# Per-expert tile counts at run time: TensorEngine work of the mixture-of-experts stage placed in branches selected by a count of routed tokens

A Trainium2 kernel in raw Bass, reviewed for correctness before it was run.

## The reference

~~~python
import numpy as np
import jax
import jax.numpy as jnp
def _softmax(x, axis=-1):
    return jax.nn.softmax(x, axis=axis)
def _gelu(x):
    return jax.nn.gelu(x, approximate=True)
def _silu(x):
    return jax.nn.silu(x)
def _sigmoid(x):
    return jax.nn.sigmoid(x)
def _layernorm(x, axis=-1, eps=1e-05):
    m = jnp.mean(x, axis=axis, keepdims=True)
    v = jnp.var(x, axis=axis, keepdims=True)
    return (x - m) / jnp.sqrt(v + eps)
def _scatter_add(tgt, idx, src, axis=0):
    return tgt.at[idx].add(src)
def _segment_sum(src, seg, n):
    return jax.ops.segment_sum(src, seg, n)
kernel_name = 'mk_flamingo_gated_d1_seqx_r2_73bf45'
def setup_inputs(seed: int=0):
    np.random.seed(seed)
    _w = jnp.asarray
    def _rec_inputs():
        import jax
        import jax.numpy as jnp
        _rk = jax.random.key(seed)
        x = 7.22e-05 + 1 * jax.random.normal(jax.random.fold_in(_rk, 1), (2, 2048, 512), jnp.float32)
        _lenS = 2048 - jax.random.randint(jax.random.fold_in(_rk, 7), (2,), 0, max(1, 2048 // 4) + 1, jnp.int32)
        _lenS2 = 77 - jax.random.randint(jax.random.fold_in(_rk, 8), (2,), 0, max(1, 77 // 4) + 1, jnp.int32)
        _ctx_768P = jax.random.normal(jax.random.fold_in(_rk, 11), (2, 16, 384), jnp.float32)
        _ctx_768c = jax.random.dirichlet(jax.random.fold_in(_rk, 511), 0.3 * jnp.ones((16,), jnp.float32), (2, 77))
        _ctx_768t = jnp.einsum('bsk,bkd->bsd', _ctx_768c, _ctx_768P)
        _ctx_768t = _ctx_768t * jax.lax.rsqrt(jnp.mean(jnp.square(_ctx_768t)) + 1e-12) * 0.953939
        ctx_768 = -0.000191848 + 0.999787 * (_ctx_768t + 0.3 * jax.random.normal(jax.random.fold_in(_rk, 611), (2, 77, 384), jnp.float32))
        _g = jax.random.normal(jax.random.fold_in(_rk, 9001), (2, 1), jnp.float32)
        _g = jnp.sign(_g) * jnp.maximum(jnp.abs(_g), 1.0) + (_g == 0) * 1.0
        g_xattn = _g[0]
        g_ffn = _g[1]
        return (x, ctx_768, g_xattn, g_ffn)
    x, ctx_768, g_xattn, g_ffn = _rec_inputs()
    def _L0_xattn_setup():
        import jax, jax.numpy as jnp
        import numpy as np
        NUM_HEADS = 16
        CLAMP = 10000.0
        key = jax.random.key(seed)
        ks = jax.random.split(key, 8)
        B, Nq, Nkv, Cq, Ckv = (4, 1024, 1024, 512, 384)
        s_q = 1.0 / np.sqrt(Cq)
        s_kv = 1.0 / np.sqrt(Ckv)
        return {'query': jax.random.normal(ks[0], (B, Nq, Cq), jnp.float32), 'key_value': jax.random.normal(ks[1], (B, Nkv, Ckv), jnp.float32), 'Wq': jax.random.normal(ks[2], (Cq, Cq), jnp.float32) * s_q, 'bq': jnp.zeros((Cq,), jnp.float32), 'Wk': jax.random.normal(ks[3], (Ckv, Cq), jnp.float32) * s_kv, 'bk': jnp.zeros((Cq,), jnp.float32), 'Wv': jax.random.normal(ks[4], (Ckv, Cq), jnp.float32) * s_kv, 'bv': jnp.zeros((Cq,), jnp.float32), 'Wo': jax.random.normal(ks[5], (Cq, Cq), jnp.float32) * s_q, 'bo': jnp.zeros((Cq,), jnp.float32)}
    _L0_xattn_all = _L0_xattn_setup()
    _L0_xattn_in = {k: v for k, v in _L0_xattn_all.items() if k in ('Wq', 'bq', 'Wk', 'bk', 'Wv', 'bv', 'Wo', 'bo')}
    del _L0_xattn_all
    def _L0_ffn_setup():
        import math
        import jax, jax.numpy as jnp
        import numpy as np
        NUM_EXPERTS = 16
        TOP_K = 2
        CAPACITY_FACTOR = 1.25
        key = jax.random.key(seed)
        k1, k2, k3, k4 = jax.random.split(key, 4)
        d, dff, E = (512, 2048, NUM_EXPERTS)
        x = jax.random.normal(k1, (4, 1024, d), dtype=jnp.float32)
        router_w = jax.random.normal(k2, (E, d), dtype=jnp.float32) * d ** (-0.5)
        router_b = jnp.zeros((E,), dtype=jnp.float32)
        w1 = jax.random.normal(k3, (E, d, dff), dtype=jnp.float32) * 0.02
        b1 = jnp.zeros((E, dff), dtype=jnp.float32)
        w2 = jax.random.normal(k4, (E, dff, d), dtype=jnp.float32) * 0.02
        b2 = jnp.zeros((E, d), dtype=jnp.float32)
        return {'x': x, 'router_w': router_w, 'router_b': router_b, 'w1': w1, 'b1': b1, 'w2': w2, 'b2': b2}
    _L0_ffn_all = _L0_ffn_setup()
    _L0_ffn_in = {k: v for k, v in _L0_ffn_all.items() if k in ('router_w', 'router_b', 'w1', 'b1', 'w2', 'b2')}
    del _L0_ffn_all
    return {'x': x, 'ctx_768': ctx_768, 'g_xattn': g_xattn, 'g_ffn': g_ffn, 'L0_xattn_Wq': _L0_xattn_in['Wq'], 'L0_xattn_bq': _L0_xattn_in['bq'], 'L0_xattn_Wk': _L0_xattn_in['Wk'], 'L0_xattn_bk': _L0_xattn_in['bk'], 'L0_xattn_Wv': _L0_xattn_in['Wv'], 'L0_xattn_bv': _L0_xattn_in['bv'], 'L0_xattn_Wo': _L0_xattn_in['Wo'], 'L0_xattn_bo': _L0_xattn_in['bo'], 'L0_ffn_router_w': _L0_ffn_in['router_w'], 'L0_ffn_router_b': _L0_ffn_in['router_b'], 'L0_ffn_w1': _L0_ffn_in['w1'], 'L0_ffn_b1': _L0_ffn_in['b1'], 'L0_ffn_w2': _L0_ffn_in['w2'], 'L0_ffn_b2': _L0_ffn_in['b2']}
def reference(x, ctx_768, g_xattn, g_ffn, L0_xattn_Wq, L0_xattn_bq, L0_xattn_Wk, L0_xattn_bk, L0_xattn_Wv, L0_xattn_bv, L0_xattn_Wo, L0_xattn_bo, L0_ffn_router_w, L0_ffn_router_b, L0_ffn_w1, L0_ffn_b1, L0_ffn_w2, L0_ffn_b2):
    import jax
    import jax.numpy as jnp
    def _L0_xattn_ref(query, key_value, Wq, bq, Wk, bk, Wv, bv, Wo, bo):
        import jax, jax.numpy as jnp
        import numpy as np
        NUM_HEADS = 16
        CLAMP = 10000.0
        B, Nq, Cq = query.shape
        Nkv = key_value.shape[1]
        H = NUM_HEADS
        D = Cq // H
        scale = D ** (-0.5)
        q = (query @ Wq + bq).reshape(B, Nq, H, D).transpose(0, 2, 1, 3)
        k = (key_value @ Wk + bk).reshape(B, Nkv, H, D).transpose(0, 2, 1, 3)
        v = (key_value @ Wv + bv).reshape(B, Nkv, H, D).transpose(0, 2, 1, 3)
        attn = jnp.einsum('bhqd,bhkd->bhqk', q, k) * scale
        attn = jnp.clip(attn, -CLAMP, CLAMP)
        attn = jax.nn.softmax(attn, axis=-1)
        attn = jnp.where(jnp.any(jnp.isnan(attn)), jnp.asarray(1.0 / Nkv, attn.dtype), attn)
        x = jnp.einsum('bhqk,bhkd->bqhd', attn, v).reshape(B, Nq, Cq)
        return x @ Wo + bo
    def _L0_ffn_ref(x, router_w, router_b, w1, b1, w2, b2):
        import math
        import jax, jax.numpy as jnp
        import numpy as np
        NUM_EXPERTS = 16
        TOP_K = 2
        CAPACITY_FACTOR = 1.25
        E, k = (NUM_EXPERTS, TOP_K)
        B, S, d = x.shape
        tokens = B * S
        capacity = max(1, int(math.ceil(CAPACITY_FACTOR * tokens * k / E)))
        x2d = x.reshape(tokens, d)
        logits = x2d @ router_w.T + router_b
        vals, idx = jax.lax.top_k(logits, k)
        gates = jax.nn.softmax(vals, axis=-1)
        flat_e = idx.reshape(-1)
        oh = (flat_e[:, None] == jnp.arange(E)[None, :]).astype(jnp.int32)
        pos = jnp.take_along_axis(jnp.cumsum(oh, axis=0) - 1, flat_e[:, None], axis=1)[:, 0]
        kept = pos < capacity
        kept2 = kept.reshape(tokens, k)
        denom = jnp.sum(gates * kept2, axis=-1, keepdims=True)
        gates = jnp.where(kept2, gates / (denom + 1e-09), 0.0)
        slot = flat_e * capacity + pos
        slot_safe = jnp.where(kept, slot, E * capacity)
        x_rep = jnp.repeat(x2d, k, axis=0)
        buf = jnp.zeros((E * capacity + 1, d), x.dtype).at[slot_safe].set(x_rep)
        packed = buf[:E * capacity].reshape(E, capacity, d)
        h = jax.nn.gelu(jnp.einsum('ecd,edf->ecf', packed, w1) + b1[:, None, :], approximate=False)
        expert_out = jnp.einsum('ecf,efd->ecd', h, w2) + b2[:, None, :]
        eflat = expert_out.reshape(E * capacity, d)
        gathered = eflat[jnp.clip(slot, 0, E * capacity - 1)]
        w = (gates.reshape(-1) * kept.astype(x.dtype))[:, None]
        out = (gathered * w).reshape(tokens, k, d).sum(axis=1)
        return out.reshape(B, S, d)
    x = x + jnp.tanh(g_xattn[0]) * _L0_xattn_ref(_layernorm(x, axis=-1), ctx_768, L0_xattn_Wq, L0_xattn_bq, L0_xattn_Wk, L0_xattn_bk, L0_xattn_Wv, L0_xattn_bv, L0_xattn_Wo, L0_xattn_bo)
    x = x + jnp.tanh(g_ffn[0]) * _L0_ffn_ref(_layernorm(x, axis=-1), L0_ffn_router_w, L0_ffn_router_b, L0_ffn_w1, L0_ffn_b1, L0_ffn_w2, L0_ffn_b2)
    return x
_drawn_inputs = setup_inputs
def setup_inputs(seed=0):
    import zlib
    import numpy as np
    out = dict(_drawn_inputs(seed))
    spreads = {'L0_xattn_bq': (0.0, 0.1),
     'L0_xattn_bk': (0.0, 0.1),
     'L0_xattn_bv': (0.0, 0.1),
     'L0_xattn_bo': (0.0, 0.1),
     'L0_ffn_router_b': (0.0, 0.1),
     'L0_ffn_b1': (0.0, 0.1),
     'L0_ffn_b2': (0.0, 0.1)}
    factors = {}
    for name, (base, spread) in spreads.items():
        noise = np.random.default_rng([zlib.crc32(name.encode()), seed]).standard_normal(out[name].shape)
        drawn = base * np.exp(spread * noise) if base else spread * noise
        out[name] = jnp.asarray(drawn.astype(out[name].dtype))
    for name, factor in factors.items():
        out[name] = (out[name] * factor).astype(out[name].dtype)
    return out
~~~

## The kernel before

This version passed the check below.

Parts that the change does not touch are left out, as marked.

~~~python
from contextlib import ExitStack
import concourse.bass as bass
from concourse import mybir
ALU = mybir.AluOpType
ACT = mybir.ActivationFunctionType
AX = mybir.AxisListType
F32 = mybir.dt.float32
F32R = mybir.dt.float32r
BF16 = mybir.dt.bfloat16
I32 = mybir.dt.int32
P = 128
BANK = 512
class Sem:
    def __init__(self, nc, ctx, name):
        self.sem = ctx.enter_context(nc.semaphore(name))
        self.value = 0
    def up(self, ins, by=1):
        ins.then_inc(self.sem, by)
        self.value += by
        return (self, self.value)
    def dma(self, ins):
        return self.up(ins, 16)
class Buf:
    def __init__(self, ap):
        self.ap = ap
        self.ready = ()
        self.free = ()
def moe_block_kernel(nc, x, ctx_in, g_xattn, g_ffn, Wq, bq, Wk, bk, Wv, bv, Wo, bo,
                     router_w, router_b, w1, b1, w2, b2, out):
    NB, SEQ, D = x.shape
    NKV, CK = ctx_in.shape[1:]
    E, _, FF = w1.shape
    H = 16
    DH = D // H
    TOK = NB * SEQ
    TOPK = 2
    CAP = -(-5 * TOK * TOPK // (4 * E))
    CLAMP = 10000.0
    SCALE = float(DH) ** -0.5
    EPS = 1e-5
    KD = D // P
    KC = CK // P
    NG = D // P
    HG = P // DH
    SUP = BANK
    TPS = SUP // P
    NS = TOK // SUP
    SPB = SEQ // SUP
    KEYS = H * NKV
    NCH = -(-KEYS // P)
    GK = HG * NKV
    HH = H // 2
    NF = FF // P
    ST = CAP // P
    HALF = CAP // 2
    CF = BANK // P
    NC = NF // CF
    NROW = E * ST
    FAR = 1.0e6
    assert CAP % P == 0 and HALF <= BANK and KEYS <= NCH * P and NROW <= P and GK <= BANK
    pairs = [[c for c in range(NCH) if c * P < (g + 1) * GK and (c + 1) * P > g * GK] for g in range(NG)]
    pair_at = {}
    for g in range(NG):
        for c in pairs[g]:
            pair_at[c, g] = len(pair_at)
    pe, act, dve, pool, sp = nc.tensor, nc.scalar, nc.vector, nc.gpsimd, nc.sync
    x_rows = x.rearrange("b s d -> (b s) d")
    out_rows = out.rearrange("b s d -> (b s) d")
    x_sup = x_rows.rearrange("(s t p) d -> s p t d", p=P, t=TPS)
    out_sup = out_rows.rearrange("(s t p) d -> s p t d", p=P, t=TPS)
    normed = nc.dram_tensor("normed_rows", (TOK, D), F32).ap()
    normed_sup = normed.rearrange("(s t p) d -> s p t d", p=P, t=TPS)
    top = ExitStack()
    with top:
        sems = {}
        def S(name):
            if name not in sems:
                sems[name] = Sem(nc, top, name)
            return sems[name]
        seen = {}
        def wait(eng, *events):
            for event in events:
                if event is None:
                    continue
                if isinstance(event, list) or (event and not isinstance(event[0], Sem)) or event == ():
                    wait(eng, *event)
                    continue
                sem, value = event
                if seen.get((id(eng), id(sem)), 0) < value:
                    seen[id(eng), id(sem)] = value
                    eng.wait_ge(sem.sem, value)
        def sb(ctx, name, shape, dt=F32):
            return ctx.enter_context(nc.sbuf_tensor(name, shape, dt))
        ring_a = [top.enter_context(nc.psum_tensor(f"ring_a{i}", [P, BANK], F32)) for i in range(2)]
        pair = [top.enter_context(nc.psum_tensor(f"pair{i}", [P, 2, BANK], F32)) for i in range(2)]
        ring_b = [top.enter_context(nc.psum_tensor(f"ring_b{i}", [P, BANK], F32)) for i in range(2)]
        bank_a = [Buf(t) for t in ring_a]
        bank_b = [Buf(t) for t in ring_b]
        score_pair = [Buf(t) for t in pair]
        turn = {"a": 0, "b": 0, "s": 0, "m": 0}
        def take(name, banks):
            turn[name] += 1
            return banks[(turn[name] - 1) % len(banks)]
        ident = sb(top, "ident", [P, P])
        ones_f = sb(top, "ones_f", [P, P])
        tanh_g = sb(top, "tanh_g", [P, 2])
        bias_cols = sb(top, "bias_cols", [P, 2 * KD])
        b1_cols = sb(top, "b1_cols", [P, E * NF])
        router_wT = sb(top, "router_wT", [P, KD, E])
        router_b_col = sb(top, "router_b_col", [E, 1])
        bo_rows = sb(top, "bo_rows", [P, D])
        mean_v = sb(top, "mean_v", [P, NG, NB])
        nan_sums = sb(top, "nan_sums", [P, 2 * TOK // P])
        nan_total = sb(top, "nan_total", [P, 1])
        no_nan = sb(top, "no_nan", [P, 1])
        keep_mask = sb(top, "keep_mask", [P, 1], I32)
        drop_mask = sb(top, "drop_mask", [P, 1], I32)
        mean_bits = sb(top, "mean_bits", [P, NG, NB], I32)
        stats = sb(top, "stats", [P, 2, TPS, 6])
        mean_var = sb(top, "mean_var", [P, TPS, 2])
        var_eps = sb(top, "var_eps", [P, TPS])
        half_bits = sb(top, "half_bits", [P, TPS], I32)
        rstd = sb(top, "rstd", [P, TPS])
        newton = sb(top, "newton", [P, TPS])
        NSM = 4
        smax = [sb(top, f"smax{i}", [P, HH]) for i in range(NSM)]
        ssum = [sb(top, f"ssum{i}", [P, HH]) for i in range(NSM)]
        slot_token = sb(top, "slot_token", [P, NROW], I32)
        slot_gate = sb(top, "slot_gate", [P, NROW])
        lay1 = ExitStack()
        Wq_hi = sb(lay1, "Wq_hi", [P, KD, D], F32R)
        Wq_lo = sb(lay1, "Wq_lo", [P, KD, D], F32R)
        k_block = sb(lay1, "k_block", [P, NB, NG, GK])
        v_pack = sb(lay1, "v_pack", [P, NB, len(pair_at), P])
        xT_hi = Buf(sb(lay1, "xT_hi", [P, KD, SUP], F32R))
        xT_lo = Buf(sb(lay1, "xT_lo", [P, KD, SUP], F32R))
        qT = [Buf(sb(lay1, f"qT{i}", [P, NG, SUP])) for i in range(2)]
        NP = 3
        probs = [Buf(sb(lay1, f"probs{i}", [P, NCH * P])) for i in range(NP)]
        pT = [Buf(sb(lay1, f"pT{i}", [P, NCH, 2 * P])) for i in range(2)]
        lay12 = ExitStack()
        raw = ExitStack()
        Wq_raw = sb(raw, "Wq_raw", [P, KD, D])
        Wo_raw = sb(raw, "Wo_raw", [P, KD, D])
        Wk_sb = sb(raw, "Wk_sb", [P, KC, D])
        Wv_sb = sb(raw, "Wv_sb", [P, KC, D])
        ctx_sb = sb(raw, "ctx_sb", [NKV, NB, CK])
        ctxT = sb(raw, "ctxT", [P, KC, NB * NKV])
        v_sb = sb(raw, "v_sb", [NKV, NB, D])
        inv_keys = sb(raw, "inv_keys", [P, 1])
        bias_rows = sb(raw, "bias_rows", [2 * KD, P])
        b1_rows = sb(raw, "b1_rows", [P, E * NF // P, P])
        bv_row = sb(raw, "bv_row", [1, D])
        bo_row = sb(raw, "bo_row", [1, D])
# ... lines 155 to 157 left out
        attn_out = sb(lay12, "attn_out", [P, NG, TOK])
        xs = [Buf(sb(lay12, f"x_sup{i}", [P, TPS, D])) for i in range(2)]
        Wo_hi = sb(lay12, "Wo_hi", [P, KD, D], F32R)
        Wo_lo = sb(lay12, "Wo_lo", [P, KD, D], F32R)
        lay12.close()
        lay1.close()
        lay3 = top
        w_raw = [(Buf(sb(lay3, f"w1_raw{i}", [P, KD, BANK])), Buf(sb(lay3, f"w2_raw{i}", [P, CF, D])))
                 for i in range(2)]
        xg = Buf(sb(lay3, "gathered", [P, ST, D]))
        lay2 = ExitStack()
        NA = 4
        ao_hi = [Buf(sb(lay2, f"ao_hi{i}", [P, NG, P], F32R)) for i in range(NA)]
        ao_lo = [Buf(sb(lay2, f"ao_lo{i}", [P, NG, P], F32R)) for i in range(NA)]
        xn2 = [Buf(sb(lay2, f"xn2_{i}", [P, TPS, D])) for i in range(2)]
        xn2T = Buf(sb(lay2, "xn2T", [P, KD, SUP]))
        logitT = Buf(sb(lay2, "logitT", [E, SUP]))
        BT = 2 * TPS
        logits = sb(lay2, "logits", [P, BT, E])
# ... lines 177 to 180 left out
        chosen = sb(lay2, "chosen", [P, BT, E], BF16)
        taken = sb(lay2, "taken", [P, BT + 1, E], BF16)
        best = sb(lay2, "best", [P, TOPK, BT])
        best_no = sb(lay2, "best_no", [P, TOPK, BT])
# ... lines 185 to 190 left out
        gap = sb(lay2, "gap", [P, BT])
        gexp = sb(lay2, "gexp", [P, BT])
        gden = sb(lay2, "gden", [P, BT])
        gate = sb(lay2, "gate", [P, TOPK, BT])
        at_lo = [Buf(sb(lay2, f"at_lo{i}", [P, P])) for i in range(4)]
        at_hi = [Buf(sb(lay2, f"at_hi{i}", [P, 2, NROW])) for i in range(4)]
        ones_b = sb(lay2, "ones_b", [P, P], BF16)
        before = sb(lay2, "before", [P, P], BF16)
        expert_no = sb(lay2, "expert_no", [P, E])
        expert_no_far = sb(lay2, "expert_no_far", [P, E])
        token_no = sb(lay2, "token_no", [P, TOK // P])
        row_no = sb(lay2, "row_no", [P, P])
        empty = sb(lay2, "empty", [P, NROW])
        lay2.close()
        w_split = [[Buf(sb(lay3, f"{n}_{h}{i}", [P, CF, BANK], F32R)) for n in ("w1", "w2") for h in ("hi", "lo")]
                   for i in range(2)]
        xgT = [(Buf(sb(lay3, f"xgT_hi{i}", [P, KD, CAP], F32R)), Buf(sb(lay3, f"xgT_lo{i}", [P, KD, CAP], F32R)))
               for i in range(2)]
        h_full = [Buf(sb(lay3, f"h_full{i}", [P, HALF])) for i in range(3)]
        NH = 4
        h_hi = [Buf(sb(lay3, f"h_hi{i}", [P, CAP], F32R)) for i in range(NH)]
        h_lo = [Buf(sb(lay3, f"h_lo{i}", [P, CAP], F32R)) for i in range(NH)]
        b2_rows = [Buf(sb(lay3, f"b2_rows{i}", [P, D])) for i in range(2)]
        y = Buf(sb(lay3, "y", [P, ST, D]))
        def row(v):
            return v.rearrange("(a n) -> a n", a=1)
        def bc(ap, shape, dim=None):
            return ap.to_broadcast(shape)
        def load_x(s):
            b = xs[s % NS % 2]
            wait(sp, b.free)
            b.ready = S(f"load_x{s % NS % 2}").dma(sp.dma_start(b.ap[:], x_sup[s % NS]))
        S_small = S("load_small")
        for dst, src in ((ctx_sb[:], ctx_in.rearrange("b j c -> j b c")),
                         (bias_rows[0:KD, :], bq.rearrange("(k p) -> k p", p=P)),
                         (bias_rows[KD:2 * KD, :], bk.rearrange("(k p) -> k p", p=P)),
                         (bv_row[:], row(bv)), (bo_row[:], row(bo)),
# ... lines 228 to 239 left out
        const = S("pool_const")
        wait(pool, const.up(pool.memset(ident[:], 0.0)))
        const.up(pool.affine_select(out=ident[:], in_=ident[:], compare_op=ALU.not_equal, fill=1.0, base=0,
                                    pattern=[[-1, P]], channel_multiplier=1))
        const.up(pool.memset(inv_keys[:], 1.0 / NKV))
# ... lines 245 to 247 left out
        for b in range(NP):
            const_done = const.up(pool.memset(probs[b].ap[:, KEYS:NCH * P], 0.0))
        def late_constants():
            wait(pool, attn_done)
            wait(pool, const.up(pool.memset(before[:], 1.0)))
            const.up(pool.affine_select(out=before[:], in_=before[:], compare_op=ALU.is_gt, fill=0.0, base=0,
                                        pattern=[[1, P]], channel_multiplier=-1))
            const.up(pool.memset(ones_b[:], 1.0))
            for dst, base, pattern, rows in ((expert_no, 0, [[1, E]], 0), (expert_no_far, 100, [[1, E]], 0),
                                             (row_no, 0, [[1, P]], 0), (token_no, 1, [[P, TOK // P]], 1)):
                done = const.up(pool.iota(dst[:], pattern=pattern, base=base, channel_multiplier=rows,
                                          allow_small_or_imprecise_dtypes=True))
            return done
        wait(act, small)
        tanh_done = S("act_tanh").up(act.activation(tanh_g[:], gate_in[:], ACT.Tanh))
        def evac_copy(eng, dst, src, sem):
            if eng is act:
                return sem.up(act.activation(dst, src, ACT.Copy))
            return sem.up(eng.tensor_copy(dst, src))
        wait(pe, small, ident_done)
        setup_pe, setup_dve = S("pe_setup"), S("dve_setup")
        for b in range(NB):
            bank = take("a", bank_a)
            wait(pe, bank.free)
            for k in range(KC):
                ins = pe.transpose(bank.ap[:, k * NKV:(k + 1) * NKV], ctx_sb[:, b, k * P:(k + 1) * P],
                                   ident[0:NKV, 0:NKV])
            wait(dve, setup_pe.up(ins))
            for k in range(KC):
                ctx_turned = setup_dve.up(dve.tensor_copy(ctxT[:, k, b * NKV:(b + 1) * NKV],
                                                          bank.ap[:, k * NKV:(k + 1) * NKV]))
            bank.free = ctx_turned
        bank = take("a", bank_a)
        wait(pe, bank.free)
        pe.transpose(bank.ap[:, 0:2 * KD], bias_rows[:], ident[0:2 * KD, 0:2 * KD])
        for k in range(KD):
            pe.transpose(bank.ap[:, 16 + k * E:16 + (k + 1) * E], rw_rows[:, k * P:(k + 1) * P], ident[0:E, 0:E])
        for r in range(E * NF // P):
            ins = pe.transpose(bank.ap[:, 128 + r * P:128 + (r + 1) * P], b1_rows[:, r, :], ident[:])
        wait(dve, setup_pe.up(ins))
        setup_dve.up(dve.tensor_copy(bias_cols[:], bank.ap[:, 0:2 * KD]))
        setup_dve.up(dve.tensor_copy(router_wT[:].rearrange("p k e -> p (k e)"), bank.ap[:, 16:16 + KD * E]))
        cols_done = setup_dve.up(dve.tensor_copy(b1_cols[:], bank.ap[:, 128:128 + E * NF]))
        bank.free = cols_done
        bank = take("a", bank_a)
        wait(pe, bank.free)
        wait(dve, setup_pe.up(pe.matmul(bank.ap[:], ones_f[0:1, :], bo_row[:], start=True, stop=True)), tanh_done)
        bank.free = setup_dve.up(dve.tensor_scalar(bo_rows[:], bank.ap[:], tanh_g[:, 0:1], None, ALU.mult))
        wait(pe, wk_in, ctx_turned)
        wait(dve, cols_done, k_clear)
        for g in range(NG):
            bank = take("a", bank_a)
            wait(pe, bank.free)
            for k in range(KC):
# ... lines 302 to 304 left out
            for b in range(NB):
                for a in range(HG):
                    q = slice(a * DH, (a + 1) * DH)
                    k_done = setup_dve.up(dve.tensor_scalar(
                        k_block[q, b, g, a * NKV:(a + 1) * NKV], bank.ap[q, b * NKV:(b + 1) * NKV],
# ... lines 310 to 345 left out
        def split_wo():
# ... lines 347 to 349 left out
            return S("pool_wo").up(pool.tensor_tensor(Wo_lo[:], Wo_raw[:], Wo_hi[:], ALU.subtract))
        def chained(sem, steps):
            for emit in steps:
                wait(dve, (sem, sem.value) if sem.value else None)
                sem.up(emit())
                yield
# ... lines 356 to 387 left out
        def normalise(dst, src):
            wait(dve, (ln, ln.value))
            for t in range(TPS):
                ln.up(dve.tensor_scalar(dst[:, t, :], src[:, t, :], mean_var[:, t, 0:1], rstd[:, t:t + 1],
# ... lines 392 to 402 left out
        def turn_x(s, k):
# ... lines 404 to 408 left out
            turned = S("pe_turn_x").up(ins)
            wait(act, turned, xT_hi.free)
            hi = S("act_xT").up(act.activation(xT_hi.ap[:, k, :], bank.ap[:], ACT.Copy))
            wait(dve, turned, hi, xT_lo.free)
            lo = S("dve_xT").up(dve.tensor_tensor(xT_lo.ap[:, k, :], bank.ap[:], xT_hi.ap[:, k, :], ALU.subtract))
            bank.free = (hi, lo)
            xT_hi.ready, xT_lo.ready = hi, lo
            if k == KD - 1:
                b.free = turned
        def split_products(acc, ks, w_hi, w_lo, m_hi, m_lo, first=True, last=True):
            ins = None
            for i, k in enumerate(ks):
# ... lines 421 to 471 left out
        def normal_probs(u):
# ... lines 473 to 483 left out
            draw(1)
            wait(dve, total)
            r = n.up(dve.reciprocal(sm[:], sm[:]))
            wait(pool, r, e)
# ... lines 488 to 490 left out
        def turn_probs(tile, part):
            pr, dst = probs[tile % NP], pT[tile // 2 % 2]
            t = tile % 2
            for c0 in (range(0, 8, 4) if part == 0 else range(8, NCH, 4)):
# ... lines 495 to 500 left out
                eng = dve if c0 == 4 else act
                wait(eng, turned, dst.free)
                bank.free = evac_copy(eng, dst.ap[:, cs[0]:cs[-1] + 1, t * P:(t + 1) * P],
                                      bank.ap[:, 0:len(cs) * P].rearrange("p (c n) -> p c n", n=P),
# ... lines 505 to 507 left out
        def attend(two, g):
# ... lines 509 to 515 left out
            done = S("pe_attend").up(ins)
            wait(act, done, raw_free)
            bank.free = S("act_attn").up(act.activation(attn_out[:, g, two * 2 * P:(two + 1) * 2 * P],
                                                        bank.ap[:, 0:2 * P], ACT.Copy))
# ... lines 520 to 535 left out
        UNITS = 2 * TPS
        units = UNITS * NS
        TURN, ATTEND = 5, 9
# ... lines 539 to 563 left out
        guard = S("dve_guard")
        wait(dve, (S("act_nan"), S("act_nan").value))
        wait(pe, guard.up(dve.tensor_reduce(nan_total[:], nan_sums[:], AX.X, ALU.add)))
        bank = take("a", bank_a)
        wait(pe, bank.free)
        summed = S("pe_guard").up(pe.matmul(bank.ap[:, 0:1], ones_f[:], nan_total[:], start=True, stop=True))
        wait(dve, summed)
        wait(dve, guard.up(dve.tensor_copy(nan_total[:], bank.ap[:, 0:1])))
        bank.free = (guard, guard.value)
        wait(dve, guard.up(dve.tensor_tensor(no_nan[:], nan_total[:], nan_total[:], ALU.is_equal)))
        guard.up(dve.tensor_scalar(drop_mask[:], no_nan[:], 1.0, None, ALU.subtract))
        wait(dve, guard.up(dve.tensor_scalar(keep_mask[:], no_nan[:], -1.0, None, ALU.mult)))
        wait(dve, guard.up(dve.tensor_tensor(mean_bits[:].rearrange("p g b -> p (g b)"),
                                             mean_v[:].bitcast(I32).rearrange("p g b -> p (g b)"),
# ... lines 578 to 589 left out
        NT = TOK // P
# ... lines 591 to 596 left out
        def split_attn(v):
# ... lines 598 to 600 left out
            hi.ready = S("act_ao").up(act.activation(hi.ap[:], src, ACT.Copy))
            wait(pool, hi.ready, lo.free)
            lo.ready = S("pool_ao").up(pool.tensor_tensor(lo.ap[:], src, hi.ap[:], ALU.subtract))
        based = {}
# ... lines 605 to 609 left out
        def project_out(v):
            bank = take("a", bank_a)
            hi, lo = ao_hi[v % NA], ao_lo[v % NA]
            wait(pe, bank.free, hi.ready, lo.ready, wo_done)
            ins = split_products(bank.ap[:], range(KD), lambda k: hi.ap[:, k, :], lambda k: lo.ap[:, k, :],
                                 lambda k: Wo_hi[:, k, :], lambda k: Wo_lo[:, k, :])
            hi.free = lo.free = S("pe_y").up(ins)
            return bank
        def residual(v, bank):
            s, t = divmod(v, TPS)
            b = xs[s % 2]
            wait(dve, (S("pe_y"), S("pe_y").value), based[v])
            added = S("dve_resid").up(dve.scalar_tensor_tensor(
                out=b.ap[:, t, :], in0=bank.ap[:], scalar=tanh_g[:, 0:1], in1=b.ap[:, t, :], op0=ALU.mult,
# ... lines 624 to 640 left out
        def turn_rows_out(s, k):
# ... lines 642 to 646 left out
            turned = S("pe_turn_n").up(ins)
            wait(act, turned, xn2T.free)
            xn2T.ready = bank.free = S("act_nT").up(act.activation(xn2T.ap[:, k, :], bank.ap[:], ACT.Copy))
            if k == KD - 1:
# ... lines 651 to 660 left out
        def turn_logits(s, at):
# ... lines 662 to 665 left out
            logitT.free = S("pe_router").up(ins)
            wait(dve, logitT.free, (route, route.value))
            logit_turn_bank.free = route.up(dve.tensor_copy(
                logits[:, at:at + TPS, :].rearrange("p t e -> p (t e)"), logit_turn_bank.ap[:, 0:TPS * E]))
        table_products = [0]
        def route_batch(v0, nt):
# ... lines 672 to 675 left out
            T = slice(0, nt)
# ... lines 677 to 695 left out
            chosen_all = (route, route.value)
            wait(pe, chosen_all, count_bank.free)
            acc = count_bank.ap[:, 0:nt * E]
            pe.matmul(acc, before[:], chosen[:, T, :].rearrange("p t e -> p (t e)"), start=True, stop=False)
# ... lines 700 to 738 left out
            one = S("dve_one_hot")
            wait(dve, (route, route.value))
            for t in range(nt):
                for k in range(TOPK):
                    i = table_products[0] % len(at_lo)
                    lo, hi = at_lo[i], at_hi[i]
                    col = slot_hi[:, k, t:t + 1]
                    wait(dve, lo.free)
                    one.up(dve.tensor_scalar(lo.ap[:], row_no[:], slot_lo[:, k, t:t + 1], None, ALU.is_equal))
                    yield
# ... lines 749 to 755 left out
                    lo.free = S("pe_table").up(pe.matmul(
                        table_bank.ap[:, 0:2 * NROW], lo.ap[:], hi.ap[:].rearrange("p c r -> p (c r)"),
                        start=table_products[0] == 1, stop=table_products[0] == TOPK * NT))
                    yield
        def load_chunk(n):
            e, c = divmod(n, NC)
            for i, (buf, src) in enumerate(zip(w_raw[n % 2], (
                    w1[e].rearrange("(k p) f -> p k f", p=P)[:, :, c * BANK:(c + 1) * BANK],
                    w2[e].rearrange("(f p) d -> p f d", p=P)[:, c * CF:(c + 1) * CF, :]))):
                wait(sp, buf.free)
                buf.ready = S(f"load_w{i + 1}_{n % 2}").dma(sp.dma_start(buf.ap[:], src))
        def split_chunk(n, i):
            src, hi, lo = w_raw[n % 2][i], w_split[n % 2][2 * i], w_split[n % 2][2 * i + 1]
            wait(act, src.ready, hi.free, stage2_done)
            hi.ready = S("act_whi").up(act.activation(hi.ap[:], src.ap[:], ACT.Copy))
            wait(dve, src.ready, hi.ready, lo.free, stage2_done)
            lo.ready = S("dve_wlo").up(dve.tensor_tensor(lo.ap[:], src.ap[:], hi.ap[:], ALU.subtract))
            src.free = (hi.ready, lo.ready)
        for b in (*ao_hi, *ao_lo, *xn2, xn2T, logitT, *at_lo, *at_hi):
            b.free = (attn_done, b.free)
# ... lines 776 to 779 left out
        while left:
            n = 2 if left > 2 else 1
            batches.append((NS - left, n))
            left -= n
        batch_of = {s: (s0, n) for s0, n in batches for s in range(s0, s0 + n)}
        tasks = {}
        def at_unit(v, f, *args):
            tasks.setdefault(v, []).append((f, args))
        def start_chain(c):
            chains.insert(0, c)
            return c
        routing = [None]
        def start_routing(s0, n):
            routing[0] = start_chain(route_batch(s0 * TPS, n * TPS))
# ... lines 794 to 803 left out
        for s in range(NS):
            v = (s + 1) * TPS
            s0, n = batch_of[s]
            normed_at, turned_at, router_at, routed_at = ((0, 0, 0, 0) if s == NS - 1 else
                                                             (1, 1, 2, 3) if s == NS - 2 else (1, 2, 3, 4))
            at_unit(v, start_norm, s)
            at_unit(v + normed_at, end_norm, s)
            for k in range(KD):
                at_unit(v + (normed_at if k < KD // 2 else turned_at), turn_rows_out, s, k)
            at_unit(v + router_at, router, s)
            v += routed_at
# ... lines 815 to 817 left out
            if s == s0 + n - 1:
                at_unit(v, start_routing, s0, n)
        at_unit(NT - 2 * TPS, load_chunk, 0)
        at_unit(NT - 2 * TPS, load_chunk, 1)
        for g in range(NG):
            guard_tile(0, g)
# ... lines 824 to 827 left out
        for v in range(NT + 1):
# ... lines 829 to 834 left out
            if v < NT:
                s, t = divmod(v, TPS)
                residual(v, bank)
                draw(4)
                if s + 1 < NS and t < 2:
                    guard_tile(s + 1, 2 * t)
                    draw(2)
                    guard_tile(s + 1, 2 * t + 1)
                if v + 2 < NT:
                    split_attn(v + 2)
                    add_bo(v + 2)
                draw(5)
        assert not [v for v in tasks if v > NT]
        end_routing()
        out_written = (stored, stored.value)
        normed_written = tuple((q, q.value) for q in stored_norm)
        wait(dve, (S("pe_table"), S("pe_table").value))
        route.up(dve.tensor_copy(slot_gate[:], table_bank.ap[:, NROW:2 * NROW]))
        wait(dve, route.up(dve.tensor_scalar(empty[:], table_bank.ap[:, 0:NROW], 1.0, FAR, ALU.is_lt, ALU.mult)))
        table_done = route.up(dve.scalar_tensor_tensor(out=slot_token[:], in0=table_bank.ap[:, 0:NROW], scalar=-1.0,
                                                       in1=empty[:], op0=ALU.add, op1=ALU.add))
        stage2_done = (table_done, out_written, *normed_written)
        all_banks = [Buf(ring_a[0]), Buf(ring_a[1]), Buf(pair[0][:, 0, :]), Buf(pair[0][:, 1, :]),
                     Buf(pair[1][:, 0, :]), Buf(pair[1][:, 1, :]), Buf(ring_b[0]), Buf(ring_b[1])]
        for n, old in enumerate((bank_a[0], bank_a[1], logit_bank, logit_turn_bank, count_bank, table_bank,
                                 bank_b[0], bank_b[1])):
            all_banks[n].free = table_done if old is table_bank else old.free
        y_banks, m_banks = all_banks[:ST], all_banks[ST:]
        wait(pool, attn_done)
        cleared = S("pool_clear").up(pool.memset(xg.ap[:], 0.0))
        wait(pool, cleared)
        def gather(e):
            wait(pool, table_done, *normed_written, xg.free)
            for t in range(ST):
                i = e * ST + t
                xg.ready = S("gather").dma(pool.indirect_dma_start(
                    xg.ap[:, t, :], None, normed, bass.IndirectOffsetOnAxis(ap=slot_token[:, i:i + 1], axis=0),
                    bounds_check=TOK - 1, oob_is_err=False))
        def load_b2(e):
            b = b2_rows[e % 2]
            wait(sp, b.free, stage2_done)
            b.ready = S(f"load_b2_{e % 2}").dma(sp.dma_start(b.ap[:], b2[e].partition_broadcast(P)))
        def turn_rows(e, t):
            hi_b, lo_b = xgT[e % 2]
            bank = take("m", m_banks)
            wait(pe, bank.free, xg.ready)
            for k in range(KD):
                ins = pe.transpose(bank.ap[:, k * P:(k + 1) * P], xg.ap[:, t, k * P:(k + 1) * P], ident[:])
            turned = S("pe_turn_g").up(ins)
            sl = slice(t * P, (t + 1) * P)
            src = bank.ap[:, :].rearrange("p (k n) -> p k n", n=P)
            wait(act, turned, hi_b.free, stage2_done)
            hi = S("act_gT").up(act.activation(hi_b.ap[:, :, sl], src, ACT.Copy))
            wait(dve, turned, hi, lo_b.free, stage2_done)
            lo = S("dve_gT").up(dve.tensor_tensor(lo_b.ap[:, :, sl], src, hi_b.ap[:, :, sl], ALU.subtract))
            bank.free = (hi, lo)
            hi_b.ready, lo_b.ready = hi, lo
            if t == ST - 1:
                xg.free = turned
        def hidden(q, half):
            e, f = divmod(q, NF)
            n, j = divmod(q, CF)
            w_hi, w_lo = w_split[n % 2][0], w_split[n % 2][1]
            x_hi, x_lo = xgT[e % 2]
            bank = take("m", m_banks)
            wait(pe, bank.free, x_hi.ready, x_lo.ready, w_hi.ready, w_lo.ready)
            sl = slice(half * HALF, (half + 1) * HALF)
            c = slice(j * P, (j + 1) * P)
            ins = split_products(bank.ap[:, 0:HALF], range(KD), lambda k: w_hi.ap[:, k, c], lambda k: w_lo.ap[:, k, c],
                                 lambda k: x_hi.ap[:, k, sl], lambda k: x_lo.ap[:, k, sl])
            done = S("pe_hidden").up(ins)
            if half == 1:
                if j == CF - 1:
                    w_hi.free = w_lo.free = done
                if f == NF - 1:
                    x_hi.free = x_lo.free = done
            hh, hl, hf = h_hi[q % NH], h_lo[q % NH], h_full[(2 * q + half) % len(h_full)]
            bias = b1_cols[:, q:q + 1]
            wait(act, done, hf.free, stage2_done)
            full = S("act_gelu").up(act.activation(hf.ap[:], bank.ap[:, 0:HALF], ACT.Gelu, bias=bias))
            wait(act, hh.free)
            hi = S("act_gelu").up(act.activation(hh.ap[:, sl], bank.ap[:, 0:HALF], ACT.Gelu, bias=bias))
            bank.free = hi
            wait(dve, full, hi, hl.free, stage2_done)
            lo = S("dve_hlo").up(dve.tensor_tensor(hl.ap[:, sl], hf.ap[:], hh.ap[:, sl], ALU.subtract))
            hf.free = lo
            hh.ready, hl.ready = hi, lo
        def start_y(e):
            b = b2_rows[e % 2]
            wait(dve, b.ready, y.free, stage2_done)
            for t in range(ST):
                i = e * ST + t
                y.ready = S("dve_y").up(dve.tensor_scalar(y.ap[:, t, :], b.ap[:], slot_gate[:, i:i + 1], None, ALU.mult))
            b.free = y.ready
        def down(q):
            e, f = divmod(q, NF)
            n, j = divmod(q, CF)
            w_hi, w_lo = w_split[n % 2][2], w_split[n % 2][3]
            hh, hl = h_hi[q % NH], h_lo[q % NH]
            for t in range(ST):
                bank = y_banks[t]
                sl = slice(t * P, (t + 1) * P)
                wait(pe, hh.ready, hl.ready, w_hi.ready, w_lo.ready, bank.free if f == 0 else None)
                ins = split_products(bank.ap[:, :], [j], lambda k: hh.ap[:, sl], lambda k: hl.ap[:, sl],
                                     lambda k: w_hi.ap[:, k, :], lambda k: w_lo.ap[:, k, :],
                                     first=f == 0, last=f == NF - 1)
                if f == NF - 1:
                    finish_y(e, t, bank, S("pe_down").up(ins))
            done = S("pe_down").up(ins) if f < NF - 1 else (S("pe_down"), S("pe_down").value)
            hh.free = hl.free = done
            if j == CF - 1:
                w_hi.free = w_lo.free = done
        def finish_y(e, t, bank, product):
            i = e * ST + t
            wait(dve, product, y.ready)
            bank.free = S("dve_yout").up(dve.scalar_tensor_tensor(
                out=y.ap[:, t, :], in0=bank.ap[:, :], scalar=slot_gate[:, i:i + 1], in1=y.ap[:, t, :], op0=ALU.mult,
                op1=ALU.add))
            wait(pool, bank.free, out_written, landed[e - 1] if e else None)
            landed[e] = S("scatter_out").dma(pool.indirect_dma_start(
                out_rows, bass.IndirectOffsetOnAxis(ap=slot_token[:, i:i + 1], axis=0), y.ap[:, t, :], None,
                bounds_check=TOK - 1, oob_is_err=False, compute_op=ALU.add))
            y.free = landed[e]
        landed = {}
        LAG = 2
        gather(0)
        load_b2(0)
        split_chunk(0, 0)
        for t in range(ST):
            turn_rows(0, t)
        split_chunk(0, 1)
        total = E * NF
        for q in range(total + LAG):
            if q < total:
                e, f = divmod(q, NF)
                n, j = divmod(q, CF)
                if e + 1 < E:
                    if f == 2:
                        gather(e + 1)
                        load_b2(e + 1)
                    if 8 <= f < 8 + ST:
                        turn_rows(e + 1, f - 8)
                if f == 5:
                    start_y(e)
                hidden(q, 0)
                hidden(q, 1)
                if n + 1 < E * NC:
                    if j == CF - 2:
                        split_chunk(n + 1, 0)
                    if j == CF - 1:
                        split_chunk(n + 1, 1)
                        if n + 3 < E * NC + 1:
                            load_chunk(n + 2) if n + 2 < E * NC else None
            if q >= LAG:
                down(q - LAG)
        wait(sp, out_written, *normed_written, landed[E - 1])
        wait(pool, landed[E - 1])
_INS = ['x', 'ctx_768', 'g_xattn', 'g_ffn', 'L0_xattn_Wq', 'L0_xattn_bq', 'L0_xattn_Wk', 'L0_xattn_bk',
        'L0_xattn_Wv', 'L0_xattn_bv', 'L0_xattn_Wo', 'L0_xattn_bo', 'L0_ffn_router_w', 'L0_ffn_router_b',
        'L0_ffn_w1', 'L0_ffn_b1', 'L0_ffn_w2', 'L0_ffn_b2']
_OUTS = [((2, 2048, 512), 'float32')]
def kernel(**inputs):
    import numpy as _np
    import concourse.bacc as _bacc
    from concourse import mybir as _mybir
    from concourse.bass_utils import run_bass_kernel_spmd as _run
    nc = _bacc.Bacc("TRN2", target_bir_lowering=False, num_devices=1)
    arrays, args = {}, []
    for name in _INS:
        a = _np.ascontiguousarray(inputs[name])
        arrays[f"in_{name}_dram"] = a
        args.append(nc.dram_tensor(f"in_{name}_dram", a.shape, _mybir.dt.from_np(a.dtype), kind="ExternalInput").ap())
    for i, (shape, dtype) in enumerate(_OUTS):
        dt = _mybir.dt.from_np(_np.dtype(dtype))
        args.append(nc.dram_tensor(f"out_{i}_dram", shape, dt, kind="ExternalOutput").ap())
    moe_block_kernel(nc, *args)
    r = _run(nc, [arrays], core_ids=[0])
    got = tuple(r.results[0][f"out_{i}_dram"] for i in range(len(_OUTS)))
    return got[0]
~~~

## The change

The expert stage always computed all `CAP` = 640 slots of every expert, though many experts fill only part of them. The new version counts the choices per expert with one small matmul into `choices`, loads each count on the TensorEngine, and branches to a program for 2, 3, 4 or 5 tiles of 128 slots. TensorEngine instructions are collected as `steps` and replayed once per branch. The other engines keep one straight program, and the semaphore totals are the same in every branch. The hidden layer is split into 256 + 384 columns so that each product keeps at least 256 moving columns.

~~~diff
--- before.py
+++ after.py
@@ -19,8 +19,11 @@
         self.value += by
         return (self, self.value)
     def dma(self, ins):
         return self.up(ins, 16)
+    def later(self):
+        self.value += 1
+        return (self, self.value)
 class Buf:
     def __init__(self, ap):
         self.ap = ap
         self.ready = ()
@@ -51,14 +54,17 @@
     GK = HG * NKV
     HH = H // 2
     NF = FF // P
     ST = CAP // P
-    HALF = CAP // 2
+    FULL_RATE = 256
+    LEAST = FULL_RATE // P
+    PARTS = ((0, LEAST * P), (LEAST * P, CAP))
+    WIDEST = CAP - LEAST * P
     CF = BANK // P
     NC = NF // CF
     NROW = E * ST
     FAR = 1.0e6
-    assert CAP % P == 0 and HALF <= BANK and KEYS <= NCH * P and NROW <= P and GK <= BANK
+    assert CAP % P == 0 and LEAST * P <= WIDEST <= BANK and KEYS <= NCH * P and NROW <= P and GK <= BANK
     pairs = [[c for c in range(NCH) if c * P < (g + 1) * GK and (c + 1) * P > g * GK] for g in range(NG)]
     pair_at = {}
     for g in range(NG):
         for c in pairs[g]:
@@ -77,19 +83,24 @@
             if name not in sems:
                 sems[name] = Sem(nc, top, name)
             return sems[name]
         seen = {}
-        def wait(eng, *events):
+        def unseen(eng, *events):
+            news = []
             for event in events:
                 if event is None:
                     continue
                 if isinstance(event, list) or (event and not isinstance(event[0], Sem)) or event == ():
-                    wait(eng, *event)
+                    news += unseen(eng, *event)
                     continue
                 sem, value = event
                 if seen.get((id(eng), id(sem)), 0) < value:
                     seen[id(eng), id(sem)] = value
-                    eng.wait_ge(sem.sem, value)
+                    news.append(event)
+            return news
+        def wait(eng, *events):
+            for sem, value in unseen(eng, *events):
+                eng.wait_ge(sem.sem, value)
         def sb(ctx, name, shape, dt=F32):
             return ctx.enter_context(nc.sbuf_tensor(name, shape, dt))
         ring_a = [top.enter_context(nc.psum_tensor(f"ring_a{i}", [P, BANK], F32)) for i in range(2)]
         pair = [top.enter_context(nc.psum_tensor(f"pair{i}", [P, 2, BANK], F32)) for i in range(2)]
@@ -126,8 +137,9 @@
         smax = [sb(top, f"smax{i}", [P, HH]) for i in range(NSM)]
         ssum = [sb(top, f"ssum{i}", [P, HH]) for i in range(NSM)]
         slot_token = sb(top, "slot_token", [P, NROW], I32)
         slot_gate = sb(top, "slot_gate", [P, NROW])
+        choices = sb(top, "choices", [1, E], I32)
         lay1 = ExitStack()
         Wq_hi = sb(lay1, "Wq_hi", [P, KD, D], F32R)
         Wq_lo = sb(lay1, "Wq_lo", [P, KD, D], F32R)
         k_block = sb(lay1, "k_block", [P, NB, NG, GK])
@@ -205,9 +217,9 @@
         w_split = [[Buf(sb(lay3, f"{n}_{h}{i}", [P, CF, BANK], F32R)) for n in ("w1", "w2") for h in ("hi", "lo")]
                    for i in range(2)]
         xgT = [(Buf(sb(lay3, f"xgT_hi{i}", [P, KD, CAP], F32R)), Buf(sb(lay3, f"xgT_lo{i}", [P, KD, CAP], F32R)))
                for i in range(2)]
-        h_full = [Buf(sb(lay3, f"h_full{i}", [P, HALF])) for i in range(3)]
+        h_full = [Buf(sb(lay3, f"h_full{i}", [P, WIDEST])) for i in range(3)]
         NH = 4
         h_hi = [Buf(sb(lay3, f"h_hi{i}", [P, CAP], F32R)) for i in range(NH)]
         h_lo = [Buf(sb(lay3, f"h_lo{i}", [P, CAP], F32R)) for i in range(NH)]
         b2_rows = [Buf(sb(lay3, f"b2_rows{i}", [P, D])) for i in range(2)]
@@ -852,15 +864,21 @@
         route.up(dve.tensor_copy(slot_gate[:], table_bank.ap[:, NROW:2 * NROW]))
         wait(dve, route.up(dve.tensor_scalar(empty[:], table_bank.ap[:, 0:NROW], 1.0, FAR, ALU.is_lt, ALU.mult)))
         table_done = route.up(dve.scalar_tensor_tensor(out=slot_token[:], in0=table_bank.ap[:, 0:NROW], scalar=-1.0,
                                                        in1=empty[:], op0=ALU.add, op1=ALU.add))
-        stage2_done = (table_done, out_written, *normed_written)
+        wait(pe, (route, route.value), count_bank.free)
+        summed = S("pe_count").up(pe.matmul(count_bank.ap[0:1, 0:E], ones_b[:, 0:1], taken[:, 0, :], start=True,
+                                            stop=True))
+        wait(dve, summed)
+        choices_done = route.up(dve.tensor_copy(choices[:], count_bank.ap[0:1, 0:E]))
+        count_bank.free = choices_done
+        stage2_done = (choices_done, out_written, *normed_written)
         all_banks = [Buf(ring_a[0]), Buf(ring_a[1]), Buf(pair[0][:, 0, :]), Buf(pair[0][:, 1, :]),
                      Buf(pair[1][:, 0, :]), Buf(pair[1][:, 1, :]), Buf(ring_b[0]), Buf(ring_b[1])]
         for n, old in enumerate((bank_a[0], bank_a[1], logit_bank, logit_turn_bank, count_bank, table_bank,
                                  bank_b[0], bank_b[1])):
             all_banks[n].free = table_done if old is table_bank else old.free
-        y_banks, m_banks = all_banks[:ST], all_banks[ST:]
+        y_banks, m_banks = all_banks[1:1 + ST], [all_banks[0], *all_banks[1 + ST:]]
         wait(pool, attn_done)
         cleared = S("pool_clear").up(pool.memset(xg.ap[:], 0.0))
         wait(pool, cleared)
         def gather(e):
@@ -873,15 +891,36 @@
         def load_b2(e):
             b = b2_rows[e % 2]
             wait(sp, b.free, stage2_done)
             b.ready = S(f"load_b2_{e % 2}").dma(sp.dma_start(b.ap[:], b2[e].partition_broadcast(P)))
-        def turn_rows(e, t):
+        steps = []
+        def pe_step(events, emit):
+            news = unseen(pe, *events)
+            def step(tiles):
+                for sem, value in news:
+                    pe.wait_ge(sem.sem, value)
+                emit(tiles)
+            steps.append(step)
+        def play(tiles):
+            for step in steps:
+                step(tiles)
+        def play_by_count(count, least, most):
+            if least == most:
+                play(least)
+                return
+            middle = (least + most) // 2
+            with pe.If(count <= middle * P):
+                play_by_count(count, least, middle)
+            with pe.Else():
+                play_by_count(count, middle + 1, most)
+        def turn_rows(e, t, bank):
             hi_b, lo_b = xgT[e % 2]
-            bank = take("m", m_banks)
-            wait(pe, bank.free, xg.ready)
-            for k in range(KD):
-                ins = pe.transpose(bank.ap[:, k * P:(k + 1) * P], xg.ap[:, t, k * P:(k + 1) * P], ident[:])
-            turned = S("pe_turn_g").up(ins)
+            turned = S("pe_turn_g").later()
+            def emit(tiles):
+                for k in range(KD):
+                    ins = pe.transpose(bank.ap[:, k * P:(k + 1) * P], xg.ap[:, t, k * P:(k + 1) * P], ident[:])
+                ins.then_inc(turned[0].sem, 1)
+            pe_step((bank.free, xg.ready), emit)
             sl = slice(t * P, (t + 1) * P)
             src = bank.ap[:, :].rearrange("p (k n) -> p k n", n=P)
             wait(act, turned, hi_b.free, stage2_done)
             hi = S("act_gT").up(act.activation(hi_b.ap[:, :, sl], src, ACT.Copy))
@@ -890,61 +929,75 @@
             bank.free = (hi, lo)
             hi_b.ready, lo_b.ready = hi, lo
             if t == ST - 1:
                 xg.free = turned
-        def hidden(q, half):
-            e, f = divmod(q, NF)
+        def hidden(e, f):
+            q = e * NF + f
             n, j = divmod(q, CF)
             w_hi, w_lo = w_split[n % 2][0], w_split[n % 2][1]
             x_hi, x_lo = xgT[e % 2]
-            bank = take("m", m_banks)
-            wait(pe, bank.free, x_hi.ready, x_lo.ready, w_hi.ready, w_lo.ready)
-            sl = slice(half * HALF, (half + 1) * HALF)
             c = slice(j * P, (j + 1) * P)
-            ins = split_products(bank.ap[:, 0:HALF], range(KD), lambda k: w_hi.ap[:, k, c], lambda k: w_lo.ap[:, k, c],
-                                 lambda k: x_hi.ap[:, k, sl], lambda k: x_lo.ap[:, k, sl])
-            done = S("pe_hidden").up(ins)
-            if half == 1:
-                if j == CF - 1:
-                    w_hi.free = w_lo.free = done
-                if f == NF - 1:
-                    x_hi.free = x_lo.free = done
-            hh, hl, hf = h_hi[q % NH], h_lo[q % NH], h_full[(2 * q + half) % len(h_full)]
+            banks = [take("m", m_banks) for _ in PARTS]
+            done = [S("pe_hidden").later() for _ in PARTS]
+            def emit(tiles):
+                for i, (lo, hi) in enumerate(PARTS):
+                    if tiles * P <= lo:
+                        continue
+                    sl = slice(lo, max(min(hi, tiles * P), lo + FULL_RATE))
+                    ins = split_products(banks[i].ap[:, 0:sl.stop - lo], range(KD), lambda k: w_hi.ap[:, k, c],
+                                         lambda k: w_lo.ap[:, k, c], lambda k: x_hi.ap[:, k, sl],
+                                         lambda k: x_lo.ap[:, k, sl])
+                    ins.then_inc(done[i][0].sem, 2 if i == 0 and tiles * P <= hi else 1)
+            pe_step([b.free for b in banks] + [x_hi.ready, x_lo.ready, w_hi.ready, w_lo.ready], emit)
+            if j == CF - 1:
+                w_hi.free = w_lo.free = done[1]
+            if f == NF - 1:
+                x_hi.free = x_lo.free = done[1]
+            hh, hl = h_hi[q % NH], h_lo[q % NH]
             bias = b1_cols[:, q:q + 1]
-            wait(act, done, hf.free, stage2_done)
-            full = S("act_gelu").up(act.activation(hf.ap[:], bank.ap[:, 0:HALF], ACT.Gelu, bias=bias))
-            wait(act, hh.free)
-            hi = S("act_gelu").up(act.activation(hh.ap[:, sl], bank.ap[:, 0:HALF], ACT.Gelu, bias=bias))
-            bank.free = hi
-            wait(dve, full, hi, hl.free, stage2_done)
-            lo = S("dve_hlo").up(dve.tensor_tensor(hl.ap[:, sl], hf.ap[:], hh.ap[:, sl], ALU.subtract))
-            hf.free = lo
-            hh.ready, hl.ready = hi, lo
+            for i, (lo, hi) in enumerate(PARTS):
+                sl, src = slice(lo, hi), banks[i].ap[:, 0:hi - lo]
+                hf = h_full[(2 * q + i) % len(h_full)]
+                full_h = hf.ap[:, 0:hi - lo]
+                wait(act, done[i], hf.free, stage2_done)
+                full = S("act_gelu").up(act.activation(full_h, src, ACT.Gelu, bias=bias))
+                wait(act, hh.free)
+                high = S("act_gelu").up(act.activation(hh.ap[:, sl], src, ACT.Gelu, bias=bias))
+                banks[i].free = high
+                wait(dve, full, high, hl.free, stage2_done)
+                low = S("dve_hlo").up(dve.tensor_tensor(hl.ap[:, sl], full_h, hh.ap[:, sl], ALU.subtract))
+                hf.free = low
+            hh.ready, hl.ready = high, low
         def start_y(e):
             b = b2_rows[e % 2]
             wait(dve, b.ready, y.free, stage2_done)
             for t in range(ST):
                 i = e * ST + t
                 y.ready = S("dve_y").up(dve.tensor_scalar(y.ap[:, t, :], b.ap[:], slot_gate[:, i:i + 1], None, ALU.mult))
             b.free = y.ready
-        def down(q):
-            e, f = divmod(q, NF)
+        def down(e, f):
+            q = e * NF + f
             n, j = divmod(q, CF)
             w_hi, w_lo = w_split[n % 2][2], w_split[n % 2][3]
             hh, hl = h_hi[q % NH], h_lo[q % NH]
-            for t in range(ST):
-                bank = y_banks[t]
-                sl = slice(t * P, (t + 1) * P)
-                wait(pe, hh.ready, hl.ready, w_hi.ready, w_lo.ready, bank.free if f == 0 else None)
-                ins = split_products(bank.ap[:, :], [j], lambda k: hh.ap[:, sl], lambda k: hl.ap[:, sl],
-                                     lambda k: w_hi.ap[:, k, :], lambda k: w_lo.ap[:, k, :],
-                                     first=f == 0, last=f == NF - 1)
-                if f == NF - 1:
-                    finish_y(e, t, bank, S("pe_down").up(ins))
-            done = S("pe_down").up(ins) if f < NF - 1 else (S("pe_down"), S("pe_down").value)
-            hh.free = hl.free = done
+            done = [S("pe_down").later() for _ in (range(ST) if f == NF - 1 else range(1))]
+            def emit(tiles):
+                for t in range(tiles):
+                    sl = slice(t * P, (t + 1) * P)
+                    ins = split_products(y_banks[t].ap[:, :], [j], lambda k: hh.ap[:, sl], lambda k: hl.ap[:, sl],
+                                         lambda k: w_hi.ap[:, k, :], lambda k: w_lo.ap[:, k, :],
+                                         first=f == 0, last=f == NF - 1)
+                    if t == tiles - 1:
+                        ins.then_inc(done[0][0].sem, len(done) if f < NF - 1 else ST - t)
+                    elif f == NF - 1:
+                        ins.then_inc(done[0][0].sem, 1)
+            pe_step([hh.ready, hl.ready, w_hi.ready, w_lo.ready] + ([b.free for b in y_banks] if f == 0 else []), emit)
+            hh.free = hl.free = done[-1]
             if j == CF - 1:
-                w_hi.free = w_lo.free = done
+                w_hi.free = w_lo.free = done[-1]
+            if f == NF - 1:
+                for t in range(ST):
+                    finish_y(e, t, y_banks[t], done[t])
         def finish_y(e, t, bank, product):
             i = e * ST + t
             wait(dve, product, y.ready)
             bank.free = S("dve_yout").up(dve.scalar_tensor_tensor(
@@ -960,34 +1013,34 @@
         gather(0)
         load_b2(0)
         split_chunk(0, 0)
         for t in range(ST):
-            turn_rows(0, t)
+            turn_rows(0, t, y_banks[t])
+        play(ST)
         split_chunk(0, 1)
-        total = E * NF
-        for q in range(total + LAG):
-            if q < total:
-                e, f = divmod(q, NF)
+        for e in range(E):
+            steps.clear()
+            for f in range(NF + LAG):
+                q = e * NF + f
                 n, j = divmod(q, CF)
-                if e + 1 < E:
-                    if f == 2:
-                        gather(e + 1)
-                        load_b2(e + 1)
-                    if 8 <= f < 8 + ST:
-                        turn_rows(e + 1, f - 8)
-                if f == 5:
-                    start_y(e)
-                hidden(q, 0)
-                hidden(q, 1)
-                if n + 1 < E * NC:
-                    if j == CF - 2:
-                        split_chunk(n + 1, 0)
-                    if j == CF - 1:
-                        split_chunk(n + 1, 1)
-                        if n + 3 < E * NC + 1:
-                            load_chunk(n + 2) if n + 2 < E * NC else None
-            if q >= LAG:
-                down(q - LAG)
+                if f < NF:
+                    if e + 1 < E:
+                        if f == 2:
+                            gather(e + 1)
+                            load_b2(e + 1)
+                        if 8 <= f < 8 + ST:
+                            turn_rows(e + 1, f - 8, take("m", m_banks))
+                    if f == 5:
+                        start_y(e)
+                    hidden(e, f)
+                    if n + 1 < E * NC and j >= CF - 2:
+                        split_chunk(n + 1, j - (CF - 2))
+                        if j == CF - 1 and n + 2 < E * NC:
+                            load_chunk(n + 2)
+                if f >= LAG:
+                    down(e, f - LAG)
+            wait(pe, choices_done)
+            play_by_count(pe.value_load(choices[0:1, e:e + 1]), LEAST, ST)
         wait(sp, out_written, *normed_written, landed[E - 1])
         wait(pool, landed[E - 1])
 _INS = ['x', 'ctx_768', 'g_xattn', 'g_ffn', 'L0_xattn_Wq', 'L0_xattn_bq', 'L0_xattn_Wk', 'L0_xattn_bk',
         'L0_xattn_Wv', 'L0_xattn_bv', 'L0_xattn_Wo', 'L0_xattn_bo', 'L0_ffn_router_w', 'L0_ffn_router_b',
~~~

## The check

The check is the build for the chip, then a run in the instruction-level simulator with its race detector on. The run must end, and the outputs must be finite and agree with the reference within bounds. The ways it can end:

A. it passes
B. a data race: two accesses to the same memory (SBUF, PSUM or DRAM) that nothing orders, a PSUM bank conflict among them
C. a semaphore race: a wait that different increments can meet, or an increment or clear that is not ordered with a wait and can change what the wait sees
D. deadlock or hang: instructions wait on each other for ever, whether the build finds the cycle, the simulator stops, or the run times out
E. NaN or inf turns up in an output or on the way
F. wrong values: finite, but they differ from the reference by more than the check allows
G. a read of memory that was never written or still holds another tile's data, or an access out of bounds
H. the build refuses the kernel: no space, an operand or instruction that the hardware rules do not allow, or a check of the builder such as low-precision accumulation
I. the chip stops the program with an error

## The review, before the run

Constants: `CAP`=640, `ST`=5, `LEAST`=2, `PARTS`=((0,256),(256,640)), `WIDEST`=384, `NF`=16, `LAG`=2.

**Semaphore totals per branch.**
- `hidden` reserves two values. With 2 tiles, part 0 adds 2 and part 1 is skipped. With 3 to 5 tiles, each part adds 1. The total is always 2.
- `down` with `f < NF - 1` adds 1 on its last tile.
- `down` at `f == NF - 1` adds `tiles-1` ones, then `ST - t` on the last tile. For 4 tiles that is 3+2, for 2 tiles 1+4. The total is always 5.
- `turn_rows` ignores `tiles` and adds 1.
- All these increments come from the in-order TensorEngine. A skipped tile's event fires together with the last real one, and nothing is then writing that bank.

**Waits inside branches.** `unseen` marks an event once, and `step` replays `news` in all four copies. No branch can miss a wait that later code assumes. Closures take per-call locals, and `emit` has its own `lo, hi, sl`.

**Count load.** `count_bank` is `all_banks[4]`, which is `y_banks[3]`. Its `free` is `choices_done`, so the unconditional `play(ST)` already waits for it. The later `wait(pe, choices_done)` may be elided, but the order holds before `value_load`.

**Branch tree.** The tests are `<=384`, then `<=256` or `<=512`. Counts above 640 reach 5 tiles, and small counts reach 2. Kept slots of an expert are filled from 0, so ceil(count/128) tiles suffice.

**Stale PSUM.**
- With 4 tiles, part 1 writes columns 0:256 and ScalarE reads 0:384. Columns 256:384 hold older data, and the h columns they feed (512:640) are not read by `down`.
- `ring_a[0]` was filled by `project_out`. `ring_b` is presumably filled 512 wide by the stage-two row transposes, though that line is not shown. A start flag clears only written bits, not data, by the Trainium skill's PSUM page.
- Each y bank is first filled by `turn_rows(0, t, y_banks[t])`, so a skipped tile gives finite × gate 0, and its slot token is out of bounds in the scatter.

**Bank reuse.** `hidden` waits for both banks' `free`, and `down` at f=0 waits for all five y banks. ScalarE and VectorE set `free` even for skipped parts. The m ring has three banks, and each wait points to work earlier in the other engines' order.

**Expert boundary.** The last two `down` calls now come before the next expert's `hidden`. `split_chunk(n+1,1)` at j=3 needs the chunk n-1 `down`, which was emitted at j=1. `start_y(e)` waits for `landed[e-1]`, whose scatters are already queued. No cycle found.

**Reused SBUF.** The count matmul still reads `ones_b` and `taken` from `lay2`. `stage2_done` was moved to `choices_done`, so w_split, xgT, h, b2 and y wait for that read.

**Space.** The peak is in stage one: about 6.0 KB top + 108,160 `lay1` + 98,304 `lay12` = about 212.4 KB, against about 212,800 bytes. The 64 bytes of `choices` fit, with little more than a hundred to spare with 32-byte padding. Stage three needs about 191 KiB.

**Numerics.** The per-partition counts are at most 32, exact in bf16, and are summed in fp32. Products for real slots are unchanged.

**Doubtful places.**
- `taken[:, 0, :]` must hold the total after the last batch. The carry copy is not shown. Without the last batch's 4 of 32 tiles, counts would fall by an eighth and a fifth tile could be lost. Batches differ in length, so a carry into row 0 at the end of each batch is the natural form.
- The least trust goes to `ins.then_inc(done[0][0].sem, ... ST - t)` and its twin in `hidden`. These are TensorEngine increments of 2 to 4, and the skill's overview page gives compute increments as 1. The builder could object. The API takes an amount, so acceptance is likelier.
- Nested `pe.If`/`pe.Else` contain only `pe` instructions.

A 70%, B 4%, C 4%, D 4%, E 2%, F 6%, G 1%, H 8%, I 1%

Forecast: A

## The result

The version passed the check.

## Why

The change needs at least three things. Every branch must leave the same semaphore totals, every skipped tile must leave harmless data behind, and the count must be ordered before it is loaded. The pass agrees with all three for the branches that ran.

**Totals.** `later` reserves values before any instruction exists, so each branch must pay the same sum. `hidden` reserves 2 and pays them through `2 if i == 0 and tiles * P <= hi else 1`. `down` at `f == NF - 1` reserves 5: with 3 tiles the increments are 1, 1, then `ST - t` = 3. A plain 1 there would leave `done[3]` and `done[4]` unmet, and VectorE would wait for ever in `finish_y`. The TensorEngine finishes matmuls in order, so an event paid early for a skipped tile still follows every earlier write to that bank.

**Waits.** `unseen` marks an event as seen when a step is recorded. `step` emits its `news` again in each of the four copies. Consulting `seen` at emission instead would have put the wait in the first copy only, and the other three would have lacked it. `steps.clear()` keeps an expert from replaying the steps and increments of an earlier one.

**Order of the count load.** The steps of expert 0 are recorded before `wait(pe, choices_done)` is reached. A first sight of that event inside those steps would have removed this wait and left `value_load` unguarded. It is safe because `y_banks[3]` is `all_banks[4]`, the old `count_bank`, whose `free` is `choices_done`. The fourth `turn_rows(0, t, y_banks[t])` waits for it, and `play(ST)` emits that wait unconditionally.

**Stale PSUM in the hidden stage.** ScalarE always reads 256 and then 384 columns, but a 3-tile or 4-tile program writes only 256 of the second part, and a 2-tile program writes none. `m_banks` is now `[all_banks[0], *all_banks[1 + ST:]]`. This moves the old `table_bank`, where the table product covers 160 columns, out of that ring and into the y banks. Had it stayed, a short first use could have read columns that the shown code never wrote. `down` reads only `range(tiles)`, so hidden columns made from old data are not used.

**Stale PSUM in the output.** `finish_y` reads all five y banks. Each is first filled 512 wide by the opening transposes of `xg`, which was cleared to 0. An empty slot has gate 0, and its `slot_token` is about 1e6, which `bounds_check=TOK - 1` drops.

**Branch choice.** The comparisons are `<=` 384, then 256 or 512, so a count on a boundary still gets enough tiles. Counts above `CAP` end at 5 tiles.

**Reused memory.** The count matmul reads `ones_b` and `taken` from `lay2`. Stage three writes over that region behind `stage2_done`, which now starts with `choices_done`. Left at `table_done`, that wait would not have ordered those writes after the matmul, and any order would have had to come from other waits.

**Not settled.** No line shown writes the running total to `taken[:, 0, :]`. The result does not say which branches ran. The mean is 512 choices per expert, so the 2-tile program may never have executed. An undercount that crossed no tile boundary would also have passed. That `ring_b` held written data over the columns read rests on lines left out.

## On a chip

The Trainium skill's overview page (Trainium Kernel Development and Optimization) gives compute semaphores an increment of 1, while this code uses TensorEngine increments of up to 4; the build accepted them and the run passed, but the result does not say which amounts were executed, and no chip run is shown. Whether the branches save time on a chip is likewise not run.

## The review in hindsight

The forecast was right. The deciding step was adding up the increments per branch with numbers: "For 4 tiles that is 3+2, for 2 tiles 1+4. The total is always 5." Following `choices_done` through `count_bank` into `play(ST)` was the other. It closed a place where the wait cache could have removed the guard of `value_load`.

The concern about `ST - t` as an amount above 1 was fair, and the pass settles it for the build, and for the simulator as far as the amounts that were executed. The concern about `taken[:, 0, :]` was marked as resting on a line not shown. The pass supports the assumption for this input without proving it.

One gap is real. The review worked out stale columns for the new banks but did not say why `y_banks` and `m_banks` were rearranged. With the old slices, `table_bank` would have sat in the ring that ScalarE reads 384 wide, and the 160-column table product would have been the thing to check. That comparison suggests that the rearrangement guards against a 384-wide read of columns that no shown line wrote; whether any were in fact unwritten rests on lines left out.

## What to carry to other kernels

When one engine branches and the others run straight code, add up the increments of every branch for each semaphore, and check that a skipped piece's event fires only after the last real write to its buffer. Where waits are cached, ask when the cache is marked and where the wait is emitted: a wait recorded inside deferred code can remove one that must come earlier. For each skipped write, find what the later full-width read sees and what keeps it out of the result, here a gate of 0, an out-of-range index and unread columns.
